# A change to a kernel

A Trainium2 kernel in raw Bass. Each change is traced through the code before it is run; then its result is given, and at the end why.

## The inputs

From the reference program:

~~~python
kernel_name = 'mk_adaln_attn_ffn_d2_seqx_r8_e5ac83'
~~~

The reference program's inputs, by name, type and shape:

~~~text
x: float32 [8, 128, 512]
itok_B_1_14: int32 [8]
itok_B_3_7: int32 [8]
itok_B_9_3973: int32 [8]
itok_Bx16_0_63: int32 [8, 16]
itok_B_207_1644: int32 [8]
L0_cond_weight: float32 [16, 512, 512]
L0_attn_Wq: float32 [512, 512]
L0_attn_Wk: float32 [512, 512]
L0_attn_Wv: float32 [512, 512]
L0_attn_Wo: float32 [512, 512]
L0_cond2_A: float32 [8, 512, 16]
L0_cond2_B: float32 [8, 16, 512]
L0_ffn_A_w: float32 [512, 512]
L0_ffn_B_w: float32 [512, 512]
L0_ffn_Wq_w: float32 [16, 512]
L0_ffn_keys: float32 [64, 16]
L1_cond_conv_w: float32 [1, 1, 5]
L1_attn_w_qkv: float32 [512, 6144]
L1_attn_w_o: float32 [4096, 512]
L1_cond2_Wq: float32 [4096, 512]
L1_cond2_Wk: float32 [1024, 512]
L1_cond2_Wv: float32 [1024, 512]
L1_cond2_Wo: float32 [512, 4096]
L1_cond2_q_norm_w: float32 [128]
L1_cond2_k_norm_w: float32 [128]
L1_cond2_k_cache: float32 [64, 32, 8, 128]
L1_cond2_v_cache: float32 [64, 32, 8, 128]
L1_ffn_gamma: float32 [512]
L1_ffn_beta: float32 [512]
L1_ffn_w1: float32 [512, 512]
L1_ffn_b1: float32 [512]
L1_ffn_w3: float32 [512, 512]
L1_ffn_b3: float32 [512]
~~~

## The kernel

This version passes the check below. Parts that the changes do not touch are left out, as marked.

~~~python
from contextlib import ExitStack
import numpy as np
import concourse.bass as bass
from concourse import mybir
ALU = mybir.AluOpType
ACT = mybir.ActivationFunctionType
AX = mybir.AxisListType.X
F32 = mybir.dt.float32
F32R = mybir.dt.float32r
BF16 = mybir.dt.bfloat16
I32 = mybir.dt.int32
P = 128
B = 8
D = 512
KT = D // P
# ... lines 16 to 21 left out
G, GH, HD = 8, 4, 128
ITEMS = G * B
# ... lines 24 to 28 left out
CHUNKS = CACHED // P
# ... lines 30 to 32 left out
MAGIC = 12582912.0
TWO_PI_HI, TWO_PI_MID, TWO_PI_LO = 6.28125, 0.0019354820251464844, -1.7484556025237907e-07
EPS_RMS, EPS_LN = 1e-6, 1e-5
# ... lines 36 to 52 left out
    inv = (1.0 / 10000.0 ** (np.arange(0, HD0, 2, dtype=np.float32) / HD0)).astype(np.float32)
# ... lines 54 to 69 left out
    root = np.sqrt(np.maximum(rel, 0).astype(np.float32))
    bias = slopes[None, :, None] * root[:, None, :]
    return np.where(rel[:, None, :] >= 0, bias, -NEG).astype(np.float32).reshape(P, G * GH * P)
class Chain:
    def __init__(self, eng, sem, n=0):
        self.eng, self.sem, self.n = eng, sem, n
    def at(self, n):
        self.n = n
    def mark(self, ins):
        ins.then_inc(self.sem, 1)
        self.n = self.n + 1
        return self.n
    def link(self, ins, after=None):
        n = self.mark(ins)
        self.eng.wait_ge(self.sem, n)
        if after:
            after(self.eng)
def wait(eng, sem, n):
    if not isinstance(n, int) or n > 0:
        eng.wait_ge(sem, n)
def pick(ap, i, n=1):
    return ap[:, bass.ds(i, n), :].rearrange("p a b -> p (a b)")
def heads(ap, n):
    return ap.rearrange("p (h d) -> p h d", h=n)
def build(nc, T):
    ctx = ExitStack()
    with ctx:
        def sb(name, shape, dt=F32):
            return ctx.enter_context(nc.sbuf_tensor(name, shape, dt))
        def sem(name):
            return ctx.enter_context(nc.semaphore(name))
        PS = ctx.enter_context(nc.psum_tensor("PS", [P, 8, 512], F32))
        def bank(k, n=512, a=0):
            return PS[:, k, a:a + n]
        consts = sb("consts", [P, NKEPT])
        x_res = sb("x_res", [P, B, D])
        identb = sb("identb", [P, P], BF16)
# ... lines 107 to 110 left out
        fw = sb("ffn_weights", [P, 6720])
        w_qkv = [sb(f"w_qkv_{part}", [P, KT, QKV], F32R) for part in ("hi", "lo")]
        w_out = [sb(f"w_out_{part}", [P, GH, D], F32R) for part in ("hi", "lo")]
        halves = sb("pool_constants", [P, 24])
# ... lines 115 to 117 left out
        rows = sb("rows", [P, G, B, CHUNKS], I32)
# ... lines 119 to 122 left out
        first, second, third = ExitStack(), ExitStack(), ExitStack()
        with first:
            def sb1(name, shape, dt=F32):
                return first.enter_context(nc.sbuf_tensor(name, shape, dt))
            arena = sb1("arena", [P, 30560])
        with second:
            def sb2(name, shape, dt=F32):
                return second.enter_context(nc.sbuf_tensor(name, shape, dt))
# ... lines 131 to 146 left out
        with third:
            def sb3(name, shape, dt=F32):
                return third.enter_context(nc.sbuf_tensor(name, shape, dt))
# ... lines 150 to 155 left out
        ident = cst["ident"]
        def area(a, n):
            return arena[:, a:a + n]
# ... lines 159 to 207 left out
        s_sc, s_max, s_pr = sem("scores0"), sem("max0"), sem("probs0")
# ... lines 209 to 211 left out
        s_dve0, s_msk = sem("dve_chain"), sem("layer0_masks")
# ... lines 213 to 222 left out
        counted = {"dve": 0, "pool": 0}
# ... lines 224 to 547 left out
            def normalise(b, j):
                n = QUADS * b + j
                dve.wait_ge(s_pr, n + 1)
                ch.link(dve.reciprocal(rinv[:, j % 4, :], rsum[:, j % 4, :]))
                dve.tensor_tensor(heads(prob[:, j % 4, :], 4), heads(prob[:, j % 4, :], 4),
                                  rinv[:, j % 4, :].unsqueeze(2).broadcast_to([P, 4, P]), ALU.mult).then_inc(s_pn, 1)
# ... lines 554 to 721 left out
        def act_layer0(act, gate, hi_of_gated, hi_of_weights1, hi_of_out_weights1, kv_copies1, q_head_copy, kT_copy1):
# ... lines 723 to 782 left out
            def cycle(b):
                more, after = b + 1 < B, b + 2 < B
# ... lines 785 to 883 left out
        a1_g, a1_xT, a1_xh, a1_xl = sem("a1_x_gated"), sem("a1_x_transposed"), sem("a1_x_hi"), sem("a1_x_lo")
# ... lines 885 to 897 left out
        acc2 = bigbuf.rearrange("p (b n) -> p b n", b=B)
        s_setup, s_row0, s_rope = sem("paged_inputs"), sem("cache_rows0"), sem("rope_tables")
        s_alibi = sem("alibi_loaded")
        s_chp = sem("pool_chain")
# ... lines 902 to 917 left out
        def pool_tables(pool):
# ... lines 919 to 933 left out
            for w in range(2):
# ... lines 935 to 937 left out
                src = angle0
                for part in (TWO_PI_HI, TWO_PI_MID, TWO_PI_LO):
                    ch.link(pool.tensor_scalar(part_a, aturn, -part, None, ALU.mult))
                    ch.link(pool.tensor_tensor(angle[:, w, :], part_a, src, ALU.add))
                    src = angle[:, w, :]
# ... lines 943 to 975 left out
        a2_q, a2_kv, a2_kcT = sem("a2_q"), sem("a2_kv"), sem("a2_cached_k_transposed")
# ... lines 977 to 980 left out
        a2_kch, a2_kcl = sem("a2_cached_k_hi"), sem("a2_cached_k_lo")
        a2_qT, a2_qTh, a2_qTl = sem("a2_q_transposed"), sem("a2_qT_hi"), sem("a2_qT_lo")
        a2_kT, a2_kTh, a2_kTl = sem("a2_k_transposed"), sem("a2_kT_hi"), sem("a2_kT_lo")
        a2_sc, a2_max, a2_ex = sem("a2_scores"), sem("a2_max"), sem("a2_exp")
# ... lines 985 to 987 left out
        a2_oh, a2_ol, a2_out, a2_acc = sem("a2_oT_hi"), sem("a2_oT_lo"), sem("a2_out"), sem("a2_added")
        s_ch2 = sem("dve_chain_attn2")
        def group_of(i):
            return i // B, i % B
        def pool_masks(pool):
            pool.wait_ge(a1_xT, B)
            for b in range(B):
                pool.tensor_scalar(keymask[:, b, 0:CACHED], cst["iota"], clen[:, b:b + 1], -NEG,
# ... lines 996 to 1006 stand in the diff
            for g in range(G):
                wait(sp, a1_wl, QPARTS * g)
                sp.dma_start(stage_qkv.rearrange("p t n -> p (t n)"),
                             T["wqkv1"][g, :, :, :].rearrange("p t n -> p (t n)")).then_inc(a1_w, 16)
                wait(sp, a1_wol, GH * g)
                sp.dma_start(stage_out.rearrange("p h n -> p (h n)"),
                             T["wo1"][g, :, :, :].rearrange("p h n -> p (h n)")).then_inc(a1_wo, 16)
# ... lines 1014 to 1019 stand in the diff
                wait(sp, a2_wl, QPARTS * g)
                sp.dma_start(stage_qkv.rearrange("p t n -> p (t n)"),
                             T["wqkv2"][g, :, :, :].rearrange("p t n -> p (t n)")).then_inc(a2_w, 16)
                wait(sp, a2_wol, GH * g)
# ... lines 1024 to 1032 stand in the diff
            return n // GH, n % GH
        X_BANK = 7, 6, 4, 5, 4, 6, 6, 7
# ... lines 1035 to 1037 left out
        def pe_attentions(pe):
# ... lines 1039 to 1051 left out
            def project_q_head(n, ks=range(KT)):
                u, r = unit_of(n)
                g, half = u // 2, u % 2
# ... lines 1055 to 1105 left out
            def project_out1(i):
                last = i == ITEMS - 1
# ... lines 1108 to 1119 left out
            def step1(i):
# ... lines 1121 to 1127 left out
                    turn_x(i - FROM_X)
                if i >= 1:
# ... lines 1130 to 1135 stand in the diff
                elif i == ITEMS - 3:
                    project_q(0, (0,))
# ... lines 1138 to 1155 left out
                elif i < 3:
                    project_q_head(2 * i + 3)
                elif n < ITEMS:
                    project_q_head(n, (3,))
                elif i == ITEMS - 3:
# ... lines 1161 to 1166 stand in the diff
                    pe.wait_ge(a1_ol, b + FROM_X)
                else:
                    wait(pe, a2_ol, b + FROM_X - ITEMS)
                    pe.wait_ge(a1_ol, ITEMS)
                for t in range(KT):
                    mm = pe.transpose(bank(6, P, t * P), x_res[:, b, t * P:(t + 1) * P], ident)
# ... lines 1173 to 1217 left out
            def scores(i):
# ... lines 1219 to 1221 left out
                for h in range(GH):
                    if h == 0:
                        wait(pe, a2_acc, i - 1)
                        if i == 0:
                            pe.wait_ge(a1_max, ITEMS)
                    if h == 2 and i == 0:
                        pe.wait_ge(a1_pTl, ITEMS)
# ... lines 1229 to 1234 stand in the diff
                        for c in range(2):
                            pe.matmul(bank(SCORE_BANK[h] + half, HALF), qT2[0][:, h, :],
                                      kT2[c][:, half * HALF:(half + 1) * HALF], start=(c == 0), stop=False)
                    for half in range(2):
                        mm = pe.matmul(bank(SCORE_BANK[h] + half, HALF), qT2[1][:, h, :],
                                       kT2[0][:, half * HALF:(half + 1) * HALF], start=False, stop=True)
# ... lines 1241 to 1269 left out
            def project_out(i):
                pe.wait_ge(a2_ol, i + 1)
                pe.wait_ge(a2_wol, GH * (i // B + 1))
                wait(pe, a2_acc, i)
                if i + 1 < ITEMS:
                    pe.wait_ge(a2_max, 4 * (i + 1) + 4)
                for h in range(GH):
                    for j, (a, c) in enumerate(PARTS):
                        mm = pe.matmul(bank(0), o2[a][:, h, :], w_out[c][:, h, :],
                                       start=(h == 0 and j == 0), stop=(h == GH - 1 and j == 2))
                mm.then_inc(a2_out, 1)
            def step(i):
# ... lines 1282 to 1294 left out
                more = i + 2 < ITEMS
# ... lines 1296 to 1301 left out
                if more:
                    project_q(i + 2, (0,) if new_weights else (2,))
                weigh(i, 1)
                if i + 1 < ITEMS:
# ... lines 1306 to 1322 stand in the diff
            def lo_of_gated(b):
                dve.wait_ge(a1_xh, b + 1)
                dve.tensor_tensor(x_lo[:, :, b, :], heads(bank(X_BANK[b]), KT), x_hi[:, :, b, :],
                                  ALU.subtract).then_inc(a1_xl, 1)
# ... lines 1327 to 1358 left out
            def lo_of_o1(i):
                dve.wait_ge(a1_oh, i + 1)
                dve.tensor_tensor(o2[1][:].rearrange("p h n -> p (h n)"), bank(6),
                                  o2[0][:].rearrange("p h n -> p (h n)"), ALU.subtract).then_inc(a1_ol, 1)
            def step1(i):
                g, b = group_of(i)
# ... lines 1365 to 1370 stand in the diff
                if i == 0:
# ... lines 1372 to 1406 left out
                        lo_of_out_weights1(g, h)
# ... lines 1408 to 1413 stand in the diff
            def lo_of_weights(g, t):
                dve.wait_ge(a2_wh, QPARTS * g + t + 1)
                a, b, k = (0, GH * HD, slice(t, t + 1)) if t < KT else (GH * HD, QKV, slice(0, KT))
                dve.tensor_tensor(w_qkv[1][:, k, a:b], stage_qkv[:, k, a:b], w_qkv[0][:, k, a:b],
                                  ALU.subtract).then_inc(a2_wl, 1)
# ... lines 1419 to 1422 left out
            def rotate_q(n):
# ... lines 1424 to 1426 left out
                src, tmp = heads(bank(7), GH), heads(swapped2[:, 0:GH * P], GH)
# ... lines 1428 to 1436 left out
            def rotate_k(n):
# ... lines 1438 to 1440 left out
                k, tmp = qk2[:, GH * P:], swapped2[:, GH * P:]
# ... lines 1442 to 1477 left out
            def normalise(i, h):
                dve.wait_ge(a2_ri, 2 * i + 1)
                dve.tensor_scalar(pr2[:, h, :], pr2[:, h, :], ri2[:, h:h + 1], None, ALU.mult).then_inc(a2_nd, 1)
# ... lines 1481 to 1486 left out
            def lo_of_o(i):
                dve.wait_ge(a2_oh, i + 1)
                dve.tensor_tensor(o2[1][:].rearrange("p h n -> p (h n)"), bank(6),
                                  o2[0][:].rearrange("p h n -> p (h n)"), ALU.subtract).then_inc(a2_ol, 1)
            def add(i):
                g, b = group_of(i)
                dve.wait_ge(a2_out, i + 1)
                if g == 0:
                    dve.tensor_copy(acc2[:, b, :], bank(0)).then_inc(a2_acc, 1)
                else:
                    dve.tensor_tensor(acc2[:, b, :], bank(0), acc2[:, b, :], ALU.add).then_inc(a2_acc, 1)
            def step(i):
# ... lines 1499 to 1504 stand in the diff
                    lo_of_o(i - 1)
                reciprocals(i, (0, 1))
                normalise(i, 0)
                normalise(i, 1)
# ... lines 1509 to 1511 left out
                if more:
                    rotate_q(i + 1)
                    rotate_k(i + 1)
                if i + ITEMS - FROM_X < B:
# ... lines 1516 to 1527 stand in the diff
                if more:
# ... lines 1529 to 1538 left out
                lo_of_probs(i, 3)
# ... lines 1540 to 1548 stand in the diff
            dve.wait_ge(s_rope, 1)
# ... lines 1550 to 1558 stand in the diff
                wait(act, a1_xT, b - 1)
                act.activation(hb[:, b % 2, :], x_res[:, b, :], ACT.Copy, scale=gate8[:, b:b + 1]).then_inc(a1_g, 1)
            def hi_of_gated(b):
                act.wait_ge(a1_xT, b + 1)
                act.activation(x_hi[:, :, b, :], heads(bank(X_BANK[b]), KT), ACT.Copy).then_inc(a1_xh, 1)
# ... lines 1564 to 1593 left out
            def exps1(i):
                act.wait_ge(a1_max, i + 1)
                for h in range(GH):
                    op = act.activation(pr1(i)[:, h * P:(h + 1) * P], pr1(i)[:, h * P:(h + 1) * P], ACT.Exp,
                                        bias=nm1[:, h:h + 1], scale=-1.0, accum_out=rs1[:, h:h + 1])
# ... lines 1599 to 1606 left out
            def step1(i):
# ... lines 1608 to 1623 left out
                    hi_of_cached_k(0)
# ... lines 1625 to 1630 stand in the diff
                if i in (1, 2):
# ... lines 1632 to 1648 left out
                elif i < 3:
                    q_head_copy(2 * i + 3)
                elif i + 1 + GH < ITEMS:
                    q_head_copy(i + 1 + GH)
                if i == ITEMS - 3:
# ... lines 1654 to 1659 stand in the diff
            def hi_of_weights(g, t):
# ... lines 1661 to 1711 left out
            def normalise(i, h):
                act.wait_ge(a2_ri, 2 * i + 2)
                act.activation(pr2[:, h, :], pr2[:, h, :], ACT.Copy, scale=ri2[:, h:h + 1]).then_inc(a2_na, 1)
# ... lines 1715 to 1720 left out
            def hi_of_o(i):
                act.wait_ge(a2_pv, NC * (i + 1))
                if i:
                    act.wait_ge(a2_out, i)
                else:
                    act.wait_ge(a1_out, ITEMS)
                act.activation(o2[0][:].rearrange("p h n -> p (h n)"), bank(6), ACT.Copy).then_inc(a2_oh, 1)
            def step(i):
                g, b = group_of(i)
                more, after = i + 1 < ITEMS, i + 2 < ITEMS
# ... lines 1731 to 1736 left out
                if more:
                    k_squares(i + 1)
# ... lines 1739 to 1744 stand in the diff
                    hi_of_x(i + ITEMS - FROM_X)
                hi_of_probs(i, 0)
                hi_of_probs(i, 1)
# ... lines 1748 to 1753 stand in the diff
                    hi_of_out_weights(g, 0)
                    hi_of_out_weights(g, 1)
                hi_of_probs(i, 2)
                if more:
# ... lines 1758 to 1764 left out
                    hi_of_out_weights(g, 3)
# ... lines 1766 to 1779 stand in the diff
                g, b = group_of(n)
                wait(pool, a2_kcT, n)
                for c in range(CHUNKS):
                    pool.indirect_dma_start(out=kcache[:, c, :], out_offset=None, in_=T["kcache"],
                                            in_offset=bass.IndirectOffsetOnAxis(ap=rows[:, g, b, c:c + 1], axis=0)
# ... lines 1785 to 1792 left out
            def lo_of_cached_v(n):
                pool.wait_ge(a2_vch, n + 1)
                pool.tensor_tensor(vc2[1][:].rearrange("p c d -> p (c d)"), vcache[:].rearrange("p c d -> p (c d)"),
                                   vc2[0][:].rearrange("p c d -> p (c d)"), ALU.subtract).then_inc(a2_vcl, 1)
            def factors(n):
                pool.wait_ge(a2_sqq, n + 1)
                pool.wait_ge(a2_sqk, n + 1)
# ... lines 1800 to 1805 stand in the diff
            load_values(0)
            factors(0)
            load_keys(1)
            for i in range(ITEMS):
                lo_of_cached_v(i)
                if i + 1 < ITEMS:
                    load_values(i + 1)
# ... lines 1813 to 1990 stand in the diff
                sp.dma_start(T["out"][bass.ds(b, 1), :, :].rearrange("b s d -> s b d"),
                             x_res[:, bass.ds(b, 1), :]).then_inc(s_store, 16)
            sp.wait_ge(s_store, 16 * B)
        block = ctx.enter_context(nc.Block())
        @block.sync
# ... lines 1996 to 2021 stand in the diff
    arrays = layout({k: np.asarray(v) for k, v in inputs.items()})
    nc = bacc.Bacc("TRN2", target_bir_lowering=False, num_devices=1)
    T = {k: nc.dram_tensor(f"in_{k}", a.shape, mybir.dt.from_np(a.dtype), kind="ExternalInput").ap()
         for k, a in arrays.items()}
    T["out"] = nc.dram_tensor("out_x", (B, P, D), F32, kind="ExternalOutput").ap()
# ... lines 2027 to 2065 left out
~~~

## The check

Each version is built for the chip and then run in the instruction-level simulator with its race detector on. The run must end, and the outputs must be finite and agree with the reference within bounds. A version can fail by a data race, a semaphore race, a deadlock, NaN or inf, wrong values, a read of memory that it has not written, or a refusal by the build. The simulator fills memory that was never written with NaN and refuses most reads of bytes that still belong to an earlier tile.

## Change 1, to the kernel above

~~~diff
--- before.py
+++ after.py
@@ -996,11 +996,40 @@
                                    ALU.is_ge, ALU.mult).then_inc(a2_mask, 1)
                 pool.memset(keymask[:, b, CACHED:NKEY], 0.0).then_inc(a2_mask, 1)
         ALIBI_PART = G * GH // 2
+        UNITS_Q = 2 * KT
+        unit_rows = [area(20480 + D * s, D) for s in range(2)]
+        unit_q16 = [area(21504 + D // 2 * s, D // 2).bitcast(BF16) for s in range(2)]
+        unit_T16 = [area(22016 + D // 2 * s, D // 2).bitcast(BF16) for s in range(2)]
+        unit_step, unit_inv = area(30208, UNITS_Q), area(30208 + UNITS_Q, UNITS_Q)
+        wT_kept = nc.dram_tensor("quantised_weights", [P, 2, KT, D], BF16).ap()
+        step_kept = nc.dram_tensor("weight_steps", [UNITS_Q * P], F32).ap()
+        UNIT_ITEM = [10 + 8 * (n // 2) + 2 * (n % 2) for n in range(UNITS_Q)]
+        s_wn, s_wst = sem("quant_weights_loaded"), sem("quant_weights_kept")
+        s_sc, s_qa, s_qc = sem("row_steps"), sem("rows_scaled"), sem("rows_clamped")
+        s_hq, s_hT, s_hTc = sem("rows_quantised"), sem("quantised_transposed"), sem("quantisedT_copied")
+        s_lin, s_dr, s_act, s_gelu = sem("linear"), sem("linear1_read"), sem("gelu_input"), sem("gelu")
+        s_ev, s_dq, s_fin = sem("linear2_scaled"), sem("linear2_dequantised"), sem("sequence_done")
+        s_var, s_ln, s_fi = sem("variances"), sem("rows_normalised"), sem("quant_inputs_loaded")
+        def hbank(k, half=0):
+            return bank(k).bitcast(BF16)[:, half * D:(half + 1) * D]
         def sp_attentions(sp):
             def table(part):
                 h = part * ALIBI_PART
                 sp.dma_start(alibi[:, h:h + ALIBI_PART, :].rearrange("p h n -> p (h n)"),
                              T["alibi"][:, h * P:(h + ALIBI_PART) * P]).then_inc(s_alibi, 16)
+            def load_units(first):
+                if first == 0:
+                    sp.wait_ge(a1_xT, B)
+                for n in (first, first + 1):
+                    wait(sp, s_hq, n - 1)
+                    t = n % KT
+                    sp.dma_start(unit_rows[n % 2], T["w3" if n >= KT else "w1"][t * P:(t + 1) * P, :]).then_inc(s_wn, 16)
+            def keep_units(first):
+                for n in (first, first + 1):
+                    sp.wait_ge(s_hTc, n + 1)
+                    t = n % KT
+                    sp.dma_start(wT_kept[:, n // KT, :, t * P:(t + 1) * P],
+                                 unit_T16[n % 2].rearrange("p (k n) -> p k n", k=KT)).then_inc(s_wst, 16)
             sp.wait_ge(s_prec, 3)
             table(0)
             sp.wait_ge(s_ymm, B)
@@ -1014,6 +1043,12 @@
                 if g == 0:
                     sp.wait_ge(s_x2, B)
                     table(1)
+                if 3 <= g < 7:
+                    keep_units(2 * g - 6)
+                if 2 <= g < 6:
+                    load_units(2 * g - 4)
+            sp.wait_ge(s_sc, UNITS_Q)
+            sp.dma_start(step_kept.rearrange("(n p) -> p n", p=P), unit_step, allow_slow_non_contiguous=True).then_inc(s_wst, 16)
             sp.wait_ge(a1_wl, QPARTS * G)
             sp.wait_ge(a1_wol, GH * G)
             for g in range(G):
@@ -1024,9 +1059,31 @@
                 sp.dma_start(stage_out.rearrange("p h n -> p (h n)"),
                              T["wo2"][g, :, :, :].rearrange("p h n -> p (h n)")).then_inc(a2_wo, 16)
             sp.wait_ge(a2_wl, QPARTS * G)
+            sp.wait_ge(s_wst, 16 * (UNITS_Q + 1))
+            sp.dma_start(wT16.rearrange("p w t n -> p (w t n)"),
+                         wT_kept.rearrange("p w t n -> p (w t n)")).then_inc(s_fi, 16)
+            sp.dma_start(wrow.rearrange("p w n -> p (w n)"), step_kept.partition_broadcast(P)).then_inc(s_fi, 16)
             sp.wait_ge(a2_wol, GH * G)
-            for w, name in enumerate(("w1", "w3")):
-                sp.dma_start(wnat[w], T[name].rearrange("(t p) n -> p t n", p=P)).then_inc(s_fi, 16)
+            for w, (bias, ln) in enumerate((("b1", "gamma"), ("b3", "beta"))):
+                sp.dma_start(lnrow[:, w, :], T[ln].partition_broadcast(P)).then_inc(s_fi, 16)
+                sp.dma_start(brow[:, w, :], T[bias].partition_broadcast(P)).then_inc(s_fi, 16)
+        wT16 = area(0, KT * D).bitcast(BF16).rearrange("p (w t n) -> p w t n", w=2, t=KT)
+        wrow = area(2048, 2 * D).rearrange("p (w n) -> p w n", w=2)
+        brow = area(3072, 2 * D).rearrange("p (w n) -> p w n", w=2)
+        lnrow = area(4096, 2 * D).rearrange("p (w n) -> p w n", w=2)
+        XT_TILE = B * P
+        h16 = [area(5120 + XT_TILE * w, D // 2).bitcast(BF16) for w in range(2)]
+        hT16 = [area(5120 + XT_TILE * (2 + w), D // 2).bitcast(BF16) for w in range(2)]
+        stats, mv = area(9216, 6 * B).rearrange("p (b n) -> p b n", b=B), area(9264, 2 * B).rearrange("p (b n) -> p b n", b=B)
+        var, rstd, magic = area(9280, B), area(9288, B), area(9296, 2)
+        qstep, qinv = area(9304, 2 * B), area(9320, 2 * B)
+        idle = area(9336, 1)
+        LAST = ITEMS - B
+        ORDER = [(0, 0), (1, 0)]
+        for _b in range(2, B - 2):
+            ORDER += [(_b - 2, 1), (_b, 0)]
+        ORDER += [(4, 1), (6, 0), (5, 1), (6, 1), (7, 0), (7, 1)]
+        NTH = {bw: n + UNITS_Q for n, bw in enumerate(ORDER)}
         qT1 = qT1a, qT1b
         PARTS = (0, 0), (0, 1), (1, 0)
         def unit_of(n):
@@ -1130,6 +1187,8 @@
                     project_out1(i - 1)
                 if i == 1:
                     turn_gated(B - 1)
+                if i - 2 in UNIT_ITEM:
+                    turn_unit(UNIT_ITEM.index(i - 2))
                 n = i + 1 + GH
                 if 3 <= i and n < ITEMS:
                     project_q_head(n, (0,))
@@ -1161,6 +1220,12 @@
                     project_q(0, (3,))
                 elif i == ITEMS - 1:
                     project_q(1)
+            def turn_unit(n):
+                pe.wait_ge(s_hq, n + 1)
+                wait(pe, s_hTc, n)
+                for k in range(KT):
+                    mm = pe.transpose(hbank(7)[:, k * P:(k + 1) * P], unit_q16[n % 2][:, k * P:(k + 1) * P], identb[:])
+                mm.then_inc(s_hT, 1)
             def turn_x(b):
                 pe.wait_ge(a1_acc, ITEMS - B + b + 1)
                 if b + FROM_X < ITEMS:
@@ -1229,6 +1294,11 @@
                         pe.wait_ge(a1_acc, ITEMS - 1)
                     if h == 0 and i == 1:
                         pe.wait_ge(a1_acc, ITEMS)
+                    if h == 0 and i > LAST + 2:
+                        pe.wait_ge(s_dr, i - LAST - 2)
+                    if h == 1 and i > LAST + 2:
+                        pe.wait_ge(s_hTc, NTH[i - LAST - 3, 0] + 1)
+                        wait(pe, s_ev, i - LAST - 4)
                     if h == GH - 1:
                         pe.wait_ge(a2_max, 4 * i + 1)
                     for half in range(2):
@@ -1306,17 +1376,65 @@
                     turn_k(i + 1)
                 turn_probs(i, 3)
                 turn_probs(i, 4)
+                b = i - LAST
+                if b >= 4:
+                    turn_hidden(b - 4, 1, i)
+                if b >= 2:
+                    turn_hidden(b - 2, 0, i)
                 if more:
                     project_q(i + 2, (1, 2, 3) if new_weights else (3,))
                 weigh(i, 2)
+                if b >= 4:
+                    linear(b - 4, 1, 2, i)
                 weigh(i, 3)
+                if b >= 2:
+                    linear(b - 2, 0, 0, i)
                 weigh(i, 4)
+            def turn_hidden(b, w, i=None, bk=3):
+                n = NTH[b, w]
+                pe.wait_ge(s_hq, n + 1)
+                if i is not None and i + 1 < ITEMS:
+                    pe.wait_ge(a2_kcl, i + 2)
+                else:
+                    pe.wait_ge(a2_max, 4 * ITEMS)
+                if i is None:
+                    pe.wait_ge(s_hTc, n)
+                for k in range(KT):
+                    mm = pe.transpose(hbank(bk, w)[:, k * P:(k + 1) * P], h16[w][:, k * P:(k + 1) * P], identb[:])
+                mm.then_inc(s_hT, 1)
+            def linear(b, w, bk, i=None):
+                pe.wait_ge(s_hTc, NTH[b, w] + 1)
+                pe.wait_ge(s_fi, 16 * 6)
+                if i is not None and w == 0:
+                    pe.wait_ge(a2_acc, i)
+                elif i is not None and i + 1 < ITEMS:
+                    pe.wait_ge(a2_kTl, i + 2)
+                for k in range(KT):
+                    mm = pe.matmul(bank(bk), hT16[w][:, k * P:(k + 1) * P], wT16[:, w, k, :],
+                                   start=(k == 0), stop=(k == KT - 1))
+                mm.then_inc(s_lin, 1)
+            def quantised_end():
+                turn_hidden(4, 1)
+                linear(4, 1, 2)
+                project_out(ITEMS - 1)
+                turn_hidden(6, 0, bk=1)
+                linear(6, 0, 7)
+                turn_hidden(5, 1)
+                linear(5, 1, 4)
+                turn_hidden(6, 1)
+                linear(6, 1, 5)
+                turn_hidden(7, 0, bk=1)
+                pe.wait_ge(s_ev, 5)
+                linear(7, 0, 2)
+                turn_hidden(7, 1)
+                pe.wait_ge(s_dr, 7)
+                linear(7, 1, 7)
             ffn_out, last_conv = pe_layer0(pe, turn_gated, project_q_head, project_kv1, turn_k1)
             for i in range(ITEMS):
                 step1(i)
             for i in range(ITEMS):
                 step(i)
-            project_out(ITEMS - 1)
+            quantised_end()
         def dve_attentions(dve):
             ch = Chain(dve, s_ch2)
             hh = HD // 2
@@ -1365,6 +1483,10 @@
                 softmax_max1(i)
                 if i == 1:
                     lo_of_gated(B - 1)
+                if i in UNIT_ITEM:
+                    unit_steps(UNIT_ITEM.index(i))
+                if i - 1 in UNIT_ITEM:
+                    quantise_unit(UNIT_ITEM.index(i - 1))
                 if i >= FROM_X:
                     lo_of_x(i - FROM_X)
                 normalise1(i)
@@ -1408,6 +1530,23 @@
                 lo_of_o1(i)
                 if i == 0:
                     gate_ready(B - 1)
+            def row_steps(step, inv, rows):
+                ch.link(dve.tensor_reduce(step, rows, AX, ALU.max, apply_absolute_value=True))
+                ch.link(dve.tensor_scalar(step, step, 1.0 / 127.0, 1e-8, ALU.mult, ALU.max))
+                dve.reciprocal(inv, step).then_inc(s_sc, 1)
+            def quantise(n, dst, rows, inv):
+                dve.wait_ge(s_sc, n + 1)
+                ch.link(dve.tensor_scalar(rows, rows, inv, MAGIC, ALU.mult, ALU.add))
+                ch.link(dve.tensor_scalar(rows, rows, MAGIC + 127.0, MAGIC - 127.0, ALU.min, ALU.max))
+                dve.tensor_scalar(dst, rows, MAGIC, None, ALU.subtract).then_inc(s_hq, 1)
+            def unit_steps(n):
+                dve.wait_ge(s_wn, 32 * (n // 2 + 1))
+                row_steps(unit_step[:, n:n + 1], unit_inv[:, n:n + 1], unit_rows[n % 2])
+            def quantise_unit(n):
+                if n == 0:
+                    dve.wait_ge(s_rope, 1)
+                wait(dve, s_hT, n - 1)
+                quantise(n, unit_q16[n % 2], unit_rows[n % 2], unit_inv[:, n:n + 1])
             def lo_of_x(b):
                 dve.wait_ge(a2_xh, b + 1)
                 dve.tensor_tensor(x_lo[:, :, b, :], heads(bank(6), KT), x_hi[:, :, b, :], ALU.subtract).then_inc(a2_xl, 1)
@@ -1499,6 +1638,11 @@
                 g, b = group_of(i)
                 more = i + 1 < ITEMS
                 new_weights, new_out = b == B - 2 and g < G - 1, b == 0
+                q = i - LAST
+                if q >= 2:
+                    hidden_steps(q - 2, 0)
+                if q >= 4:
+                    clamp(q - 4, 1)
                 for h in range(GH):
                     row_max(i, h)
                 if i:
@@ -1516,12 +1660,18 @@
                     lo_of_x(i + ITEMS - FROM_X)
                 lo_of_probs(i, 0)
                 lo_of_probs(i, 1)
+                if q >= 2:
+                    clamp(q - 2, 0)
                 if more:
                     lo_of_own_v(i + 1)
                     lo_of_cached_k(i + 1)
                     norm_k(i + 1)
                 if i:
                     add(i - 1)
+                if q >= 1:
+                    variance(q - 1)
+                if q >= 5:
+                    add_hidden(q - 5)
                 if new_weights:
                     lo_of_weights(g + 1, 0)
                     lo_of_weights(g + 1, 1)
@@ -1540,9 +1690,84 @@
                 if new_out:
                     lo_of_out_weights(g, 2)
                     lo_of_out_weights(g, 3)
+                if q >= 3:
+                    hidden_steps(q - 3, 1)
                 lo_of_probs(i, 4)
                 if new_weights:
                     lo_of_weights(g + 1, 4)
+                if q >= 2:
+                    dequantise1(q - 2, 0)
+            def variance(b):
+                if b == 0:
+                    dve.wait_ge(a2_kv, LAST + 2)
+                    ch.mark(dve.memset(magic[:, 0:1], MAGIC))
+                    ch.mark(dve.memset(magic[:, 1:2], -MAGIC))
+                dve.wait_ge(a2_acc, LAST + b + 1)
+                ch.link(dve.bn_stats(stats[:, b, :], acc2[:, b, :]))
+                ch.link(dve.bn_aggr(mv[:, b, :], stats[:, b, :]))
+                dve.tensor_scalar(var[:, b:b + 1], mv[:, b, 1:2], EPS_LN, None, ALU.add).then_inc(s_var, 1)
+            def hidden_steps(b, w):
+                n = NTH[b, w] - UNITS_Q
+                if w == 0 and b < B - 1:
+                    dve.wait_ge(s_ln, b + 1)
+                elif w == 1:
+                    dve.wait_ge(s_gelu, b + 1)
+                row_steps(qstep[:, n:n + 1], qinv[:, n:n + 1], acc2[:, b, :])
+            def clamp(b, w):
+                dve.wait_ge(s_qa, NTH[b, w] - UNITS_Q + 1)
+                dve.tensor_scalar(acc2[:, b, :], acc2[:, b, :], MAGIC + 127.0, MAGIC - 127.0, ALU.min,
+                                  ALU.max).then_inc(s_qc, 1)
+            def quantise_hidden(b, w):
+                n = NTH[b, w] - UNITS_Q
+                dve.wait_ge(s_hT, NTH[b - 1, w] + 1)
+                quantise(NTH[b, w], h16[w], acc2[:, b, :], qinv[:, n:n + 1])
+            def dequantise1(b, bk):
+                n = NTH[b, 0] - UNITS_Q
+                dve.wait_ge(s_lin, n + 1)
+                dve.wait_ge(s_fi, 16 * 6)
+                dve.scalar_tensor_tensor(out=acc2[:, b, :], in0=bank(bk), scalar=qstep[:, n:n + 1], in1=wrow[:, 0, :],
+                                         op0=ALU.mult, op1=ALU.mult).then_inc(s_dr, 1)
+                dve.wait_ge(s_dr, b + 1)
+                dve.tensor_tensor(acc2[:, b, :], acc2[:, b, :], brow[:, 0, :], ALU.add).then_inc(s_act, 1)
+            def dequantise2(b, bk):
+                n = NTH[b, 1] - UNITS_Q
+                dve.wait_ge(s_lin, n + 1)
+                ch.link(dve.scalar_tensor_tensor(out=acc2[:, b, :], in0=bank(bk), scalar=qstep[:, n:n + 1],
+                                                 in1=wrow[:, 1, :], op0=ALU.mult, op1=ALU.mult))
+                ch.link(dve.tensor_tensor(acc2[:, b, :], acc2[:, b, :], brow[:, 1, :], ALU.add))
+                dve.tensor_tensor(x_res[:, b, :], acc2[:, b, :], x_res[:, b, :], ALU.add).then_inc(s_fin, 1)
+            def add_hidden(b):
+                dve.wait_ge(s_dq, b + 1)
+                dve.tensor_tensor(x_res[:, b, :], acc2[:, b, :], x_res[:, b, :], ALU.add).then_inc(s_fin, 1)
+            def normalise_last(b):
+                rows = acc2[:, b, :]
+                dve.wait_ge(s_ln, b + 1)
+                ch.link(dve.tensor_scalar(rows, rows, mv[:, b, 0:1], rstd[:, b:b + 1], ALU.subtract, ALU.mult))
+                ch.link(dve.tensor_tensor(rows, rows, lnrow[:, 0, :], ALU.mult))
+                ch.link(dve.tensor_tensor(rows, rows, lnrow[:, 1, :], ALU.add))
+            def quantised_end():
+                lo_of_o(ITEMS - 1)
+                hidden_steps(6, 0)
+                clamp(4, 1)
+                hidden_steps(5, 1)
+                clamp(6, 0)
+                add(ITEMS - 1)
+                variance(7)
+                clamp(5, 1)
+                add_hidden(3)
+                dequantise1(6, 7)
+                normalise_last(7)
+                hidden_steps(6, 1)
+                quantise_hidden(6, 1)
+                hidden_steps(7, 0)
+                quantise_hidden(7, 0)
+                add_hidden(4)
+                dequantise1(7, 2)
+                add_hidden(5)
+                hidden_steps(7, 1)
+                quantise_hidden(7, 1)
+                add_hidden(6)
+                dequantise2(7, 7)
             chain0, add_ffn, gate_input, gate_ready = dve_layer0(dve, lo_of_gated, lo_of_weights1, lo_of_out_weights1, lo_of_v1)
             for i in range(ITEMS):
                 step1(i)
@@ -1550,9 +1775,7 @@
             dve.wait_ge(a2_mask, 2 * B)
             for i in range(ITEMS):
                 step(i)
-            lo_of_o(ITEMS - 1)
-            add(ITEMS - 1)
-            counted["dve"] = chain0.n
+            quantised_end()
         def act_attentions(act):
             def gate(b):
                 act.wait_ge(s_g8, b + 1)
@@ -1625,6 +1848,8 @@
                 hi_of_probs1(i)
                 if i + 1 < ITEMS:
                     kT_copy1(i + 1)
+                if i - 2 in UNIT_ITEM:
+                    unit_copy(UNIT_ITEM.index(i - 2))
                 if i == ITEMS - 1:
                     hi_of_q(0)
                     hi_of_own_k(0)
@@ -1654,6 +1879,13 @@
                     q_squares(0)
                 if i == ITEMS - 1:
                     q_squares(1)
+            def unit_copy(n):
+                act.wait_ge(s_hT, n + 1)
+                if n == 0:
+                    act.wait_ge(s_rope, 1)
+                elif n >= 2:
+                    act.wait_ge(s_wst, 16 * (n - n % 2))
+                act.activation(unit_T16[n % 2], hbank(7), ACT.Copy).then_inc(s_hTc, 1)
             def hi_of_x(b):
                 act.wait_ge(a2_xT, b + 1)
                 act.activation(x_hi[:, :, b, :], heads(bank(6), KT), ACT.Copy).then_inc(a2_xh, 1)
@@ -1739,6 +1971,11 @@
                     hi_of_own_v(i + 1)
                 normalise(i, 2)
                 normalise(i, 3)
+                q = i - LAST
+                if q >= 4:
+                    to_bf16(q - 4, 1)
+                if q >= 2:
+                    scale_hidden(q - 2, 0)
                 if more:
                     hi_of_cached_k(i + 1)
                 if i + ITEMS - FROM_X < B:
@@ -1748,6 +1985,8 @@
                 if new_weights:
                     hi_of_weights(g + 1, 0)
                     hi_of_weights(g + 1, 1)
+                if q >= 2:
+                    to_bf16(q - 2, 0)
                 if more:
                     hi_of_q(i + 1)
                 if new_out:
@@ -1766,14 +2005,66 @@
                 hi_of_probs(i, 4)
                 if new_weights:
                     hi_of_weights(g + 1, 4)
+                if q >= 4:
+                    hidden_copy(q - 4, 1)
+                if q >= 2:
+                    hidden_copy(q - 2, 0)
+                if q >= 3:
+                    scale_hidden(q - 3, 1)
+                if q >= 4:
+                    scale_linear2(q - 4, 2)
                 if after:
                     q_squares(i + 2)
+                if q >= 2:
+                    gelu(q - 2)
+                    if more:
+                        act.activation(idle, qinv[:, 0:1], ACT.Exp)
+            def scale_hidden(b, w):
+                n = NTH[b, w] - UNITS_Q
+                act.wait_ge(s_sc, NTH[b, w] + 1)
+                act.activation(acc2[:, b, :], acc2[:, b, :], ACT.Identity, bias=magic[:, 0:1],
+                               scale=qinv[:, n:n + 1]).then_inc(s_qa, 1)
+            def to_bf16(b, w):
+                act.wait_ge(s_qc, NTH[b, w] - UNITS_Q + 1)
+                if b:
+                    act.wait_ge(s_hT, NTH[b - 1, w] + 1)
+                act.activation(h16[w], acc2[:, b, :], ACT.Identity, bias=magic[:, 1:2]).then_inc(s_hq, 1)
+            def hidden_copy(b, w, bk=3):
+                act.wait_ge(s_hT, NTH[b, w] + 1)
+                if b:
+                    act.wait_ge(s_lin, NTH[b - 1, w] - UNITS_Q + 1)
+                act.activation(hT16[w], hbank(bk, w), ACT.Copy).then_inc(s_hTc, 1)
+            def gelu(b):
+                act.wait_ge(s_act, b + 1)
+                act.activation(acc2[:, b, :], acc2[:, b, :], ACT.Gelu).then_inc(s_gelu, 1)
+            def scale_linear2(b, bk):
+                n = NTH[b, 1] - UNITS_Q
+                act.wait_ge(s_lin, n + 1)
+                act.activation(acc2[:, b, :], bank(bk), ACT.Copy, scale=qstep[:, n:n + 1]).then_inc(s_ev, 1)
+            def quantised_end():
+                hi_of_o(ITEMS - 1)
+                to_bf16(4, 1)
+                scale_hidden(6, 0)
+                hidden_copy(4, 1)
+                scale_hidden(5, 1)
+                scale_linear2(4, 2)
+                to_bf16(6, 0)
+                hidden_copy(6, 0, 1)
+                to_bf16(5, 1)
+                hidden_copy(5, 1)
+                scale_linear2(5, 4)
+                gelu(6)
+                hidden_copy(6, 1)
+                scale_linear2(6, 5)
+                hidden_copy(7, 0, 1)
+                gelu(7)
+                hidden_copy(7, 1)
             gate_exp = act_layer0(act, gate, hi_of_gated, hi_of_weights1, hi_of_out_weights1, kv_copies1, q_head_copy, kT_copy1)
             for i in range(ITEMS):
                 step1(i)
             for i in range(ITEMS):
                 step(i)
-            hi_of_o(ITEMS - 1)
+            quantised_end()
         def pool_paged(pool):
             ch = Chain(pool, s_chp, counted["pool"])
             def load_keys(n):
@@ -1800,6 +2091,22 @@
                 wait(pool, a2_kr, n)
                 ch.link(pool.tensor_tensor(rtm[:, 0:5], ssq[:, 0:5], halves[:, 0:5], ALU.add))
                 pool.tensor_tensor(rs5[:, 0:5], rtm[:, 0:5], halves[:, 8:13], ALU.pow).then_inc(a2_root, 1)
+            def root(b):
+                pool.wait_ge(s_var, b + 1)
+                return pool.tensor_tensor(rstd[:, b:b + 1], var[:, b:b + 1], halves[:, 8:9], ALU.pow)
+            def layer_norm(b):
+                rows = acc2[:, b, :]
+                ch.link(root(b))
+                if b == 0:
+                    pool.wait_ge(s_fi, 16 * 6)
+                ch.link(pool.tensor_scalar(rows, rows, mv[:, b, 0:1], rstd[:, b:b + 1], ALU.subtract, ALU.mult))
+                ch.link(pool.tensor_tensor(rows, rows, lnrow[:, 0, :], ALU.mult))
+                pool.tensor_tensor(rows, rows, lnrow[:, 1, :], ALU.add).then_inc(s_ln, 1)
+            def dequantise2(b):
+                rows = acc2[:, b, :]
+                pool.wait_ge(s_ev, b + 1)
+                ch.link(pool.tensor_tensor(rows, rows, wrow[:, 1, :], ALU.mult))
+                pool.tensor_tensor(rows, rows, brow[:, 1, :], ALU.add).then_inc(s_dq, 1)
             pool.wait_ge(a1_acc, ITEMS - B)
             load_keys(0)
             pool.wait_ge(a1_sc, ITEMS)
@@ -1813,178 +2120,15 @@
                     factors(i + 1)
                 if i + 2 < ITEMS:
                     load_keys(i + 2)
-            counted["pool"] = ch.n
-        wnat = [area(a, KT * D).rearrange("p (t n) -> p t n", t=KT) for a in (0, 3072)]
-        wq16 = area(5120, KT * D // 2).bitcast(BF16).rearrange("p (t n) -> p t n", t=KT)
-        wT16 = area(6144, KT * D).bitcast(BF16).rearrange("p (w t n) -> p w t n", w=2, t=KT)
-        wrow = area(8192, 2 * D).rearrange("p (w n) -> p w n", w=2)
-        brow = area(9216, 2 * D).rearrange("p (w n) -> p w n", w=2)
-        lnrow = area(10240, 2 * D).rearrange("p (w n) -> p w n", w=2)
-        wtmp = area(11264, D)
-        wsc = area(11776, 16)
-        diag = area(11792, P)
-        ones = area(11920, P)
-        hn = area(12048, 2 * D).rearrange("p (s n) -> p s n", s=2)
-        hg = area(13072, 2 * D).rearrange("p (s n) -> p s n", s=2)
-        h16 = area(14096, D).bitcast(BF16).rearrange("p (s n) -> p s n", s=2)
-        hT16 = area(14608, D).bitcast(BF16).rearrange("p (s n) -> p s n", s=2)
-        hsc = area(15120, 4).rearrange("p (s n) -> p s n", s=2)
-        stats = area(15136, 6 * B).rearrange("p (b n) -> p b n", b=B)
-        mv = area(15184, 2 * B).rearrange("p (b n) -> p b n", b=B)
-        var, rstd = (area(15200 + 8 * i, B) for i in range(2))
-        s_fi, s_brow = sem("quant_weights_loaded"), sem("quant_rows_loaded")
-        s_wd, s_wq, s_wqT, s_wqTc, s_wr = (sem("scale_diagonal"), sem("weights_quantised"), sem("weights_transposed"),
-                                           sem("weightsT_copied"), sem("weight_scales_spread"))
-        s_lin, s_hq, s_hT, s_hTc, s_act, s_gelu = (sem("linear"), sem("hidden_quantised"), sem("hidden_transposed"),
-                                                   sem("hiddenT_copied"), sem("gelu_input"), sem("gelu"))
-        s_var, s_rstd, s_nm, s_ln = sem("variances"), sem("ln_factors"), sem("rows_normalised"), sem("rows_scaled")
-        s_fin = sem("sequence_done")
-        def sp_quant_inputs(sp):
-            sp.wait_ge(a2_acc, ITEMS)
-            for w, (bias, ln) in enumerate((("b1", "gamma"), ("b3", "beta"))):
-                sp.dma_start(lnrow[:, w, :], T[ln].partition_broadcast(P)).then_inc(s_brow, 16)
-                sp.dma_start(brow[:, w, :], T[bias].partition_broadcast(P)).then_inc(s_brow, 16)
-        def hbank(k):
-            return bank(k).bitcast(BF16)[:, 0:D]
-        def pe_quant(pe):
-            pe.wait_ge(a2_acc, ITEMS)
-            for w in range(2):
-                for t in range(KT):
-                    n = KT * w + t
-                    pe.wait_ge(s_wd, n + 1)
-                    pe.matmul(bank(w, P, t * P), ones, diag, start=True, stop=True).then_inc(s_wr, 1)
-                    pe.wait_ge(s_wq, n + 1)
-                    if n >= 2:
-                        pe.wait_ge(s_wqTc, n - 1)
-                    for k in range(KT):
-                        mm = pe.transpose(hbank(2 + t % 2)[:, k * P:(k + 1) * P],
-                                          wq16[:, t, k * P:(k + 1) * P], identb[:])
-                    mm.then_inc(s_wqT, 1)
-            def linear(pair, w, par):
-                n = 4 * pair + 2 * w + par
-                pe.wait_ge(s_hq, n + 1)
-                for k in range(KT):
-                    mm = pe.transpose(hbank(2 * w + par)[:, k * P:(k + 1) * P], h16[:, par, k * P:(k + 1) * P], identb[:])
-                mm.then_inc(s_hT, 1)
-                pe.wait_ge(s_hTc, n + 1)
-                for k in range(KT):
-                    mm = pe.matmul(bank(4 + 2 * w + par), hT16[:, par, k * P:(k + 1) * P], wT16[:, w, k, :],
-                                   start=(k == 0), stop=(k == KT - 1))
-                mm.then_inc(s_lin, 1)
-            pe.wait_ge(s_wqTc, 2 * KT)
-            pe.wait_ge(s_wcopy, 2)
-            for pair in range(0, B // 2):
-                for w in range(2):
-                    for par in range(2):
-                        linear(pair, w, par)
-        s_wcopy = sem("weight_scales_copied")
-        def dve_quant(dve):
-            ch = Chain(dve, s_dve0, counted["dve"])
-            def quantise(dst, src, per_step, tmp):
-                ch.link(dve.tensor_scalar(tmp, src, per_step, MAGIC, ALU.mult, ALU.add))
-                ch.link(dve.tensor_scalar(tmp, tmp, MAGIC, 127.0, ALU.subtract, ALU.min))
-                return dve.tensor_scalar(dst, tmp, -127.0, None, ALU.max)
-            def scale(dst, src):
-                ch.link(dve.tensor_reduce(dst, src, AX, ALU.max, apply_absolute_value=True))
-                ch.link(dve.tensor_scalar(dst, dst, 1.0 / 127.0, 1e-8, ALU.mult, ALU.max))
-            dve.wait_ge(a2_acc, ITEMS)
-            ch.mark(dve.memset(ones, 1.0))
-            for b in range(B):
-                op = dve.bn_stats(stats[:, b, :], acc2[:, b, :])
-                ch.link(op) if b == B - 1 else ch.mark(op)
-            for b in range(B):
-                op = dve.bn_aggr(mv[:, b, :], stats[:, b, :])
-                ch.link(op) if b == B - 1 else ch.mark(op)
-            dve.tensor_copy(var, mv[:, :, 1]).then_inc(s_var, 1)
-            dve.wait_ge(s_fi, 16 * 2)
-            for w in range(2):
-                scale(wsc[:, 8 * w:8 * w + KT], wnat[w])
-                ch.link(dve.reciprocal(wsc[:, 8 * w + KT:8 * w + 2 * KT], wsc[:, 8 * w:8 * w + KT]))
-                for t in range(KT):
-                    n = KT * w + t
-                    step = wsc[:, 8 * w + t:8 * w + t + 1]
-                    if n:
-                        dve.wait_ge(s_wr, n)
-                    dve.tensor_scalar(diag, ident, step, None, ALU.mult).then_inc(s_wd, 1)
-                    if n >= KT:
-                        dve.wait_ge(s_wqT, n - KT + 1)
-                    quantise(wq16[:, t, :], wnat[w][:, t, :], wsc[:, 8 * w + KT + t:8 * w + KT + t + 1],
-                             wtmp).then_inc(s_wq, 1)
-                    dve.wait_ge(s_wq, n + 1)
-                dve.wait_ge(s_wr, KT * (w + 1))
-                dve.tensor_copy(wrow[:, w, :], bank(w)).then_inc(s_wcopy, 1)
-            def normalise(b, par):
-                dve.tensor_scalar(hn[:, par, :], pick(acc2, b), mv[:, bass.ds(b, 1), 0], rstd[:, bass.ds(b, 1)],
-                                  ALU.subtract, ALU.mult).then_inc(s_nm, 1)
-            def hidden_quantise(pair, w, par, rows):
-                scale(hsc[:, par, 0:1], rows)
-                ch.link(dve.reciprocal(hsc[:, par, 1:2], hsc[:, par, 0:1]))
-                quantise(h16[:, par, :], rows, hsc[:, par, 1:2], rows).then_inc(s_hq, 1)
-                dve.wait_ge(s_hq, 4 * pair + 2 * w + par + 1)
-            def dequantise(pair, w, par):
-                dve.wait_ge(s_lin, 4 * pair + 2 * w + par + 1)
-                ch.link(dve.scalar_tensor_tensor(out=hg[:, par, :], in0=bank(4 + 2 * w + par), scalar=hsc[:, par, 0:1],
-                                                 in1=wrow[:, w, :], op0=ALU.mult, op1=ALU.mult))
-                return dve.tensor_tensor(hg[:, par, :], hg[:, par, :], brow[:, w, :], ALU.add)
-            PER = 2 * (2 * 5 + 3)
-            def pair_of(pair, last=False):
-                for par in range(2):
-                    dve.wait_ge(s_ln, 2 * pair + par + 1)
-                    hidden_quantise(pair, 0, par, hn[:, par, :])
-                if not last:
-                    for par in range(2):
-                        normalise(2 * pair + 2 + par, par)
-                for par in range(2):
-                    dequantise(pair, 0, par).then_inc(s_act, 1)
-                for par in range(2):
-                    dve.wait_ge(s_gelu, 2 * pair + par + 1)
-                    hidden_quantise(pair, 1, par, hg[:, par, :])
-                for par in range(2):
-                    ch.link(dequantise(pair, 1, par))
-                    dve.tensor_tensor(pick(x_res, 2 * pair + par), hg[:, par, :], pick(x_res, 2 * pair + par),
-                                      ALU.add).then_inc(s_fin, 1)
-                    dve.wait_ge(s_fin, 2 * pair + par + 1)
-            dve.wait_ge(s_brow, 16 * 4)
-            dve.wait_ge(s_wcopy, 2)
-            dve.wait_ge(s_rstd, 1)
-            normalise(0, 0)
-            normalise(1, 1)
-            start = ch.n
-            for pair in range(0, B // 2 - 1):
-                ch.at(start + pair * PER)
-                pair_of(pair)
-            ch.at(start + (B // 2 - 1) * PER)
-            pair_of(B // 2 - 1, last=True)
-        def act_quant(act):
-            for n in range(2 * KT):
-                act.wait_ge(s_wqT, n + 1)
-                act.activation(wT16[:, n // KT, :, (n % KT) * P:(n % KT + 1) * P],
-                               hbank(2 + n % 2).rearrange("p (k n) -> p k n", k=KT), ACT.Copy).then_inc(s_wqTc, 1)
-            def hT_copy(pair, w, par):
-                act.wait_ge(s_hT, 4 * pair + 2 * w + par + 1)
-                act.activation(hT16[:, par, :], hbank(2 * w + par), ACT.Copy).then_inc(s_hTc, 1)
-            for pair in range(0, B // 2):
-                for par in range(2):
-                    hT_copy(pair, 0, par)
-                for par in range(2):
-                    act.wait_ge(s_act, 2 * pair + par + 1)
-                    act.activation(hg[:, par, :], hg[:, par, :], ACT.Gelu).then_inc(s_gelu, 1)
-                for par in range(2):
-                    hT_copy(pair, 1, par)
-        def pool_quant(pool):
-            ch = Chain(pool, s_chp, counted["pool"])
-            pool.wait_ge(s_var, 1)
-            ch.link(pool.tensor_tensor(var, var, halves[:, 16:24], ALU.add))
-            pool.tensor_tensor(rstd, var, halves[:, 8:16], ALU.pow).then_inc(s_rstd, 1)
-            pool.wait_ge(s_brow, 16 * 4)
-            start = ch.n
-            for pair in range(0, B // 2):
-                for par in range(2):
-                    b = 2 * pair + par
-                    ch.at(start + b)
-                    pool.wait_ge(s_nm, b + 1)
-                    ch.link(pool.tensor_tensor(hn[:, par, :], hn[:, par, :], lnrow[:, 0, :], ALU.mult))
-                    pool.tensor_tensor(hn[:, par, :], hn[:, par, :], lnrow[:, 1, :], ALU.add).then_inc(s_ln, 1)
+                q = i - LAST
+                if q >= 1:
+                    layer_norm(q - 1)
+                if q >= 4:
+                    dequantise2(q - 4)
+            dequantise2(4)
+            root(7).then_inc(s_ln, 1)
+            dequantise2(5)
+            dequantise2(6)
         def sp_store(sp):
             for b in range(0, B):
                 sp.wait_ge(s_fin, b + 1)
@@ -1996,26 +2140,21 @@
         def _(sp):
             sp_layer0(sp)
             sp_attentions(sp)
-            sp_quant_inputs(sp)
             sp_store(sp)
         @block.tensor
         def _(pe):
             pe_attentions(pe)
-            pe_quant(pe)
         @block.vector
         def _(dve):
             dve_attentions(dve)
-            dve_quant(dve)
         @block.scalar
         def _(act):
             act_attentions(act)
-            act_quant(act)
         @block.gpsimd
         def _(pool):
             pool_tables(pool)
             pool_masks(pool)
             pool_paged(pool)
-            pool_quant(pool)
 def kernel(**inputs):
     import concourse.bacc as bacc
     from concourse.bass_utils import run_bass_kernel_spmd
~~~

### Trace

1. The diff, hunk by hunk.
 - SP: new views `unit_rows`, `unit_q16`, `unit_T16`, `unit_step`, `unit_inv` (arena 20480–22527 and 30208–30223), DRAM `wT_kept` and `step_kept`, about 18 semaphores including `s_sc`, `hbank(k, half)`, `load_units`, `keep_units`, and late loads into arena 0–5119.
 - Layout: `wT16`, `wrow`, `brow`, `lnrow`, `h16`, `hT16`, `stats`, `mv`, `qstep`, `qinv`, `ORDER`, `NTH`.
 - PE: `turn_unit` (bank 7), two waits in `scores`, `turn_hidden` (banks 3, 1), `linear` (0, 2, 7, 4, 5), `quantised_end`.
 - DVE: `row_steps`, `quantise`, the unit work, `hidden_steps`, `clamp`, `variance`, the dequantise functions, `quantised_end`.
 - ACT: `unit_copy`, `scale_hidden`, `to_bf16`, `hidden_copy`, `gelu`, `scale_linear2`.
 - Pool: `layer_norm`, `dequantise2`. The old quantised tail is removed, as are the five `*_quant` calls.

2. Order of the counted work. `ORDER` expands to (0,0),(1,0),(0,1),(2,0),(1,1),(3,0),(2,1),(4,0),(3,1),(5,0),(4,1),(6,0),(5,1),(6,1),(7,0),(7,1). `LAST` = 56.
 DVE's `hidden_steps`: q=2 gives (0,0); q=3 gives (1,0), then (0,1); q=4 gives (2,0),(1,1); q=7 gives (5,0),(4,1); the end gives (6,0),(5,1),(6,1),(7,0),(7,1). This agrees.
 PE's `linear`: q=2 (0,0); q=3 (1,0); q=4 (0,1),(2,0); q=7 (3,1),(5,0); then (4,1),(6,0),(5,1),(6,1),(7,0),(7,1). This agrees too. The nth-count waits are well formed, provided each semaphore starts at 0.

3. Unit pipeline. `UNIT_ITEM` = [10,12,18,20,26,28,34,36]. Loads for units 0 and 1 wait on `a1_xT`, and `s_hq` ≥ n−1 guards buffer reuse. `s_wn` is waited at 32 per pair, so both loads of the pair must land in full. `turn_unit` runs at items 12, 14, 20, and so on; `unit_copy` waits `s_hT`, and from n=2 it waits `s_wst` 16*(n−n%2), all stores of the earlier pairs. These counts close.

4. Are the new operands legal? `dequantise1` and `dequantise2` on DVE have one PSUM tensor input, the other being in SBUF. Pool's new functions touch `acc2`, `wrow`, `lnrow`, `rstd`, all SBUF. ACT bias and scale pointers are [P,1] SBUF slices. The transposes write bf16 to bf16 views of a bank with unit step and even length. None is illegal.

5. Do the counts start at 0? The new names include `s_sc, s_qa, s_qc = sem("row_steps"), ...`. The kernel already holds `s_sc, s_max, s_pr = sem("scores0"), sem("max0"), sem("probs0")` in the same function `build`. Both are assignments to one local of `build`.
 The layer-0 code is in nested functions: `normalise(b, j)` uses `s_pr` there, and `act_layer0` is a `def` called from `act_attentions`. Those bodies run only under `@block.tensor`, `@block.vector` and so on, after every assignment in `build`. A nested function reads the variable when it runs. So layer 0's score semaphore becomes "row_steps" as well, and "scores0" is left unused.

6. Does layer 0 increment it? The lines that use `s_sc` in layer 0 are left out. The name "scores0" beside `s_max` and `s_pr` points to increments for each sequence. That would leave at least eight counts before attention 1 starts. Layer 0's own waits still work, since all its users follow the rename together and DVE's row-step increments come later. No hang follows from that.

7. What then is met too early? `quantise`'s `dve.wait_ge(s_sc, n + 1)` and `scale_hidden`'s `act.wait_ge(s_sc, NTH[b, w] + 1)` ask for 1 to 24. With layer 0's residue, if it is large enough, all pass at once. SP's `sp.wait_ge(s_sc, UNITS_Q)` also passes, yet it stands after `keep_units(6)`, which waits `s_hTc` ≥ 8, so every `unit_step` column is already finished there.

8. Is `scale_hidden(q-2, 0)` still ordered by something else? In DVE's step, `hidden_steps(q-2, 0)` precedes `row_max(i, h)`, and ACT's `normalise(i, h)` waits `a2_ri`, downstream of this item's maxima. That path plausibly orders this read of `qinv`.

9. Is `scale_hidden(q-3, 1)` ordered? First trip: q=3, i=59, b=0, n=2. DVE's `hidden_steps(0, 1)` stands late in its step, after the out-weight hook, and does `tensor_reduce` on `acc2[:, 0, :]`, a link, `tensor_scalar`, a link, then `reciprocal` into `qinv[:, 2:3]`.
 ACT, after `hi_of_probs(59, 4)` and `hidden_copy(1, 0)`, issues `activation(acc2[:, 0, :], acc2[:, 0, :], ... scale=qinv[:, 2:3])`. Its printed wait is `s_sc` ≥ 11, already met. `hidden_copy(1, 0)` waits `s_hT` and `s_lin` of (0,0), neither of which follows DVE's row steps for (0,1). `lo_of_probs(i, 4)` comes after the row steps, but nothing printed makes ACT wait on it.
 So ACT may overwrite `acc2[:, 0, :]` while DVE reduces it, and may read `qinv[:, 2:3]` before the reciprocal writes it.

10. Same-engine sites. In `quantised_end` on DVE, `hidden_steps(7, 0)` is followed directly by `quantise_hidden(7, 0)`; the `reciprocal` increments only `s_sc`, and the next instruction reads `qinv` as its scalar. The wait that should separate them is already met. The Trainium skill's Vector engine page says the DRAIN does not make such a [P,1] scalar read safe. The wait on `s_hT` for (6,0) does not cover this reciprocal either.

11. Would it be a semaphore race instead? Layer 0's increments and the row-step increments are far apart and chained, so a wait already met by old counts is ordered with them. What is missing is order on the data bytes. A refused read of `qinv` before it is written is possible too.

12. The bank plan: `scores` gains waits on `s_dr`, `s_hTc` and `s_ev` before reusing banks. Parts of the bank map are left out, and no further break is printed.

13. Weighing. The renamed `s_sc` turns the row-step waits into no-ops on every schedule, if layer 0 counts on it as its name says. First met for certain is the unordered ACT/DVE pair on `acc2` and `qinv` at item 59, or an earlier unit quantise. The forecast is a data race; a semaphore race is the second choice.

Verdict before the run: it fails with a data race (chance of passing: 8 in 100).

### Result

The version failed with a data race.

~~~text
RaceCondition: Single-core race (core 0)
WRITE(ffn_weights) without proper synchronization with prior op READ(ffn_weights) which is DVE instruction #3141, but this WRITE is only synchronized with DVE instructions through #3138.
Prior Instruction I-21941 : DVE TensorReduce wait:S[gelu]>=1 out=[dt.float32@arena_set+9306:[[30560, 128], [1, 1]]] in=[dt.float32@ffn_weights_set:[[6720, 128], [1, 512]]] op=AluOpType.max axis=AxisListType.X apply_absolute_value=True  update:S[dve_chain_attn2]++1
Current Instruction I-27576 : ACT Activation wait:S[row_steps]>=11 out=[dt.float32@ffn_weights_set:[[6720, 128], [1, 512]]] in=[dt.float32@ffn_weights_set:[[6720, 128], [1, 512]], dt.float32@arena_set+9296:[[30560, 128], [1, 1]], dt.float32@arena_set+9322:[[30560, 128], [1, 1]], 0] func=ActivationFunctionType.Identity  update:S[rows_scaled]++1
~~~

## Trying a fix

Steps 5 and 9 found this. The message's `row_steps` wait of 11 on ACT is `scale_hidden(0, 1)`, met by counts likely left from layer 0; it rewrites `acc2[:, 0, :]` during DVE #3141, the `tensor_reduce` of `hidden_steps(0, 1)`. The row steps need their own semaphore variable at all five sites.

~~~diff
--- before.py
+++ after.py
@@ -1006,5 +1006,5 @@
         UNIT_ITEM = [10 + 8 * (n // 2) + 2 * (n % 2) for n in range(UNITS_Q)]
         s_wn, s_wst = sem("quant_weights_loaded"), sem("quant_weights_kept")
-        s_sc, s_qa, s_qc = sem("row_steps"), sem("rows_scaled"), sem("rows_clamped")
+        s_rowstep, s_qa, s_qc = sem("row_steps"), sem("rows_scaled"), sem("rows_clamped")
         s_hq, s_hT, s_hTc = sem("rows_quantised"), sem("quantised_transposed"), sem("quantisedT_copied")
         s_lin, s_dr, s_act, s_gelu = sem("linear"), sem("linear1_read"), sem("gelu_input"), sem("gelu")
@@ -1048,5 +1048,5 @@
                 if 2 <= g < 6:
                     load_units(2 * g - 4)
-            sp.wait_ge(s_sc, UNITS_Q)
+            sp.wait_ge(s_rowstep, UNITS_Q)
             sp.dma_start(step_kept.rearrange("(n p) -> p n", p=P), unit_step, allow_slow_non_contiguous=True).then_inc(s_wst, 16)
             sp.wait_ge(a1_wl, QPARTS * G)
@@ -1534,7 +1534,7 @@
                 ch.link(dve.tensor_reduce(step, rows, AX, ALU.max, apply_absolute_value=True))
                 ch.link(dve.tensor_scalar(step, step, 1.0 / 127.0, 1e-8, ALU.mult, ALU.max))
-                dve.reciprocal(inv, step).then_inc(s_sc, 1)
+                dve.reciprocal(inv, step).then_inc(s_rowstep, 1)
             def quantise(n, dst, rows, inv):
-                dve.wait_ge(s_sc, n + 1)
+                dve.wait_ge(s_rowstep, n + 1)
                 ch.link(dve.tensor_scalar(rows, rows, inv, MAGIC, ALU.mult, ALU.add))
                 ch.link(dve.tensor_scalar(rows, rows, MAGIC + 127.0, MAGIC - 127.0, ALU.min, ALU.max))
@@ -2022,5 +2022,5 @@
             def scale_hidden(b, w):
                 n = NTH[b, w] - UNITS_Q
-                act.wait_ge(s_sc, NTH[b, w] + 1)
+                act.wait_ge(s_rowstep, NTH[b, w] + 1)
                 act.activation(acc2[:, b, :], acc2[:, b, :], ACT.Identity, bias=magic[:, 0:1],
                                scale=qinv[:, n:n + 1]).then_inc(s_qa, 1)
~~~

With its own variable, `row_steps` starts at 0 and gains one per reciprocal: eight for the units, then sixteen in `ORDER`. A wait for 11 then follows the reciprocal of (0, 1). The waits are now real, but each producer stands ahead of its waiter, so no cycle appears in the printed code. Layer 0 gets "scores0" back. The risk is a second fault after item 59, in the bank reuse or the end, or another name shared with left-out lines. A pass is more likely than not. Chance of passing: 66 in 100.

The patched version failed with a data race.

~~~text
PsumBankConflict: PSUM bank conflict (core 0): Activation READ(PS) and the earlier PE WRITE(PS) both use PSUM bank 3, partitions 0-31, and nothing orders them: the earlier instruction is PE instruction #11001 and engine Activation is only synchronized with PE instructions through #10997. Two engines may not access one 2048-byte PSUM bank within the same 32-partition quadrant at the same time, reads included and whether or not their bytes overlap (here partitions 0-127 on PE and 0-127 on Activation): the bank is one single-ported RAM per partition and the hardware does not arbitrate. On trn2 the NEFF runs to completion and NRT reports TRAINIUM_NC_ERROR_TYPE_PSUM_COLLISION (NRT_EXEC_COMPLETED_WITH_ERR, code 1004), a colliding read can return corrupted data and a colliding Activation or DVE write is mostly dropped; measured for every pairing of a PE write, an Activation read or write and a DVE read or write in one block, clean across quadrants and across banks. Order the two with a semaphore wait, or put them on different banks. (neuron-cc's scheduler fences such pairs, in a pass concou
~~~

### A second try, on top of the first

The first fault is gone; a bank conflict that it hid now shows. An ACT read of bank 3 is synchronised with PE through #10997, while PE #11001, four instructions later, writes it. From `q >= 4`, PE's step calls `turn_hidden(b - 4, 1, i)` and then `turn_hidden(b - 2, 0, i)`, each of `KT` = 4 transposes, into two halves of bank 3. With `i` given, no `s_hTc` wait separates them. ACT's `hidden_copy(q - 4, 1)` waits for the first four only, so it likely is the read. The message is cut before it names the instructions. The change put both halves in one bank. ACT must wait for the second set too, whose `NTH` is the next count. That wait stands in `hidden_copy(q - 2, 0)`, one call later, so moving it up adds no new dependence. `quantised_end` already waits on `s_hTc`.

~~~diff
--- before.py
+++ after.py
@@ -2007,4 +2007,5 @@
                     hi_of_weights(g + 1, 4)
                 if q >= 4:
+                    act.wait_ge(s_hT, NTH[q - 2, 0] + 1)
                     hidden_copy(q - 4, 1)
                 if q >= 2:
~~~

Both transposes of the step end before ACT reads either half. PE's next write of bank 3 by `turn_hidden(q - 3, 1)` waits on a later `to_bf16`, so the copies precede it. The second set needs only `to_bf16(q - 2, 0)`, earlier on ACT, and `a2_kcl` from DVE, so no cycle arises. What remains is a further hidden conflict, in banks 0, 2 or 7 or in the end. The printed waits appear to cover those, yet the bank map is partly left out. Chance of passing: 70 in 100.

The patched version passed the check.

The passing run confirms both mends together; the second hunk was not run without the first, nor the patched version on a chip. It cures both faults and gives up the overlap of ACT's first bank copy with PE's second set.

"adds no new dependence" is false for `hidden_copy(q - 4, 1)`, which now waits for that set. "needs only" misses `a2_max`, which replaces `a2_kcl` at the last item. An `s_hTc` wait before PE's second set would also order the pair; it was not run, and whether ACT could reach its first copy without a later PE instruction rests partly on left-out lines.

## Why change 1 failed

A wait proves an event only if no other increment can fill its count; this comes from the code and the first message. The diff bound `s_sc`, already the variable of "scores0", a second time, to "row_steps", so the bodies that run later share one semaphore. That layer 0 increments it is inferred: those lines are left out, but a wait for 11 was met before DVE's reciprocal for (0, 1), and with a separate variable that race was gone. Before the change the quantised tail did its row scaling on DVE alone, with `ch.link` between the steps.

The second fault has its own rule, from the Trainium skill's page on PSUM and the second message: two engines must be ordered by bank and quadrant, not by bytes, so separate halves of a bank are no protection. The old tail gave each pair of `w` and `par` its own bank, `hbank(2 * w + par)`. A count for the first set of transposes says nothing of the set that follows it on PE, and the repair makes ACT wait for the second.

The Trainium skill calls unsynchronised access by independent engines a real hazard; on a chip ACT could overwrite rows being reduced or read `qinv` too early (not run).

The trace in hindsight. The forecast of a data race was right. Step 5 found the rebinding and step 9 named the reported pair.

False: step 1, "two waits in `scores`"; the diff adds three, on `s_dr`, `s_hTc` and `s_ev`, under two conditions. Step 9, "waits `s_hT` and `s_lin` of (0,0)"; `hidden_copy(1, 0)` waits `s_hT` for (1,0), >= 10, and only `s_lin` for (0,0). Step 12, "no further break is printed": the back-to-back writes of bank 3 by `turn_hidden` stood in the diff, and the first try's run reported a conflict on that bank.

Step 6's residue and step 8's "plausibly" rested on left-out lines; the first message shows that foreign counts exist, not how many. Step 13's doubt is settled: the ACT/DVE pair was reported. Step 10's stale-scalar fault is absent from the patched version, where the wait on `s_rowstep` follows the reciprocal's own count.

To carry over. When a change adds a semaphore variable in a function whose engine bodies run later, check that its name is not already bound there; a rebinding merges two counts and can let the new waits pass on old increments. When two sets of PE writes share a PSUM bank and a 32-partition quadrant, check that another engine's access to the first is also ordered with the writes of the second.
